# Top-2 selection moved into the mixer's batch loop, y matmuls on the tensor engine regrouped, last shared-expert weight split shared between Pool and Vector

A Trainium2 kernel in raw Bass, reviewed for correctness before it was run.

## The reference

~~~python
import numpy as np
import jax
import jax.numpy as jnp
def _softmax(x, axis=-1):
    return jax.nn.softmax(x, axis=axis)
def _gelu(x):
    return jax.nn.gelu(x, approximate=True)
def _silu(x):
    return jax.nn.silu(x)
def _sigmoid(x):
    return jax.nn.sigmoid(x)
def _layernorm(x, axis=-1, eps=1e-05):
    m = jnp.mean(x, axis=axis, keepdims=True)
    v = jnp.var(x, axis=axis, keepdims=True)
    return (x - m) / jnp.sqrt(v + eps)
def _scatter_add(tgt, idx, src, axis=0):
    return tgt.at[idx].add(src)
def _segment_sum(src, seg, n):
    return jax.ops.segment_sum(src, seg, n)
kernel_name = 'mk_recurrent_d1_jaxref_r4_7ef1b7'
def setup_inputs(seed: int=0):
    np.random.seed(seed)
    _w = jnp.asarray
    def _L0_attn_setup():
        import jax, jax.numpy as jnp
        import numpy as np
        D_MODEL = 512
        EXPAND = 2
        D_INNER = D_MODEL * EXPAND
        HEAD_DIM = 64
        NHEADS = D_INNER // HEAD_DIM
        D_STATE = 128
        NGROUPS = 1
        D_CONV = 4
        CHUNK = 64
        CONV_DIM = D_INNER + 2 * NGROUPS * D_STATE
        D_IN_PROJ = 2 * D_INNER + 2 * NGROUPS * D_STATE + NHEADS
        EPS = 1e-05
        def segsum(x):
            T = x.shape[-1]
            xc = jnp.cumsum(x, axis=-1)
            diff = xc[..., :, None] - xc[..., None, :]
            mask = jnp.tril(jnp.ones((T, T), dtype=bool))
            return jnp.where(mask, diff, -jnp.inf)
        def causal_conv1d(x, w, b):
            K = w.shape[1]
            L = x.shape[1]
            xp = jnp.pad(x, ((0, 0), (K - 1, 0), (0, 0)))
            y = b[None, None, :]
            for k in range(K):
                y = y + xp[:, k:k + L, :] * w[None, None, :, k]
            return jax.nn.silu(y)
        def ssd_chunked(x, dt, A, B, C, Dskip):
            b, l, h, p = x.shape
            g, n = (B.shape[2], B.shape[3])
            c = l // CHUNK
            xc = x.reshape(b, c, CHUNK, h, p)
            dtc = dt.reshape(b, c, CHUNK, h)
            Bh = jnp.repeat(B.reshape(b, c, CHUNK, g, n), h // g, axis=3)
            Ch = jnp.repeat(C.reshape(b, c, CHUNK, g, n), h // g, axis=3)
            dA = dtc * A[None, None, None, :]
            dAc = jnp.moveaxis(dA, 3, 1)
            A_cumsum = jnp.cumsum(dAc, axis=-1)
            Lmat = jnp.exp(segsum(dAc))
            Y_diag = jnp.einsum('bclhn,bcshn,bhcls,bcsh,bcshp->bclhp', Ch, Bh, Lmat, dtc, xc)
            decay_states = jnp.exp(A_cumsum[..., -1:] - A_cumsum)
            states = jnp.einsum('bclhn,bhcl,bclh,bclhp->bchpn', Bh, decay_states, dtc, xc)
            states = jnp.concatenate([jnp.zeros_like(states[:, :1]), states], axis=1)
            chunk_sums = jnp.pad(A_cumsum[..., -1], ((0, 0), (0, 0), (1, 0)))
            decay_chunk = jnp.exp(segsum(chunk_sums))
            new_states = jnp.einsum('bhzc,bchpn->bzhpn', decay_chunk, states)
            states_prev = new_states[:, :-1]
            state_decay_out = jnp.exp(A_cumsum)
            Y_off = jnp.einsum('bclhn,bchpn,bhcl->bclhp', Ch, states_prev, state_decay_out)
            Y = (Y_diag + Y_off).reshape(b, l, h, p) + x * Dskip[None, None, :, None]
            return Y
        def gated_rmsnorm(y, z, w):
            x = y * jax.nn.silu(z)
            gs = D_INNER // NGROUPS
            xg = x.reshape(x.shape[:-1] + (NGROUPS, gs))
            var = jnp.mean(xg * xg, axis=-1, keepdims=True)
            xg = xg * jax.lax.rsqrt(var + EPS)
            return xg.reshape(x.shape) * w[None, None, :]
        key = jax.random.key(seed)
        ks = jax.random.split(key, 9)
        B, L = (2, 512)
        return {'hidden_states': jax.random.normal(ks[0], (B, L, D_MODEL), jnp.float32), 'W_in': jax.random.normal(ks[1], (D_MODEL, D_IN_PROJ), jnp.float32) * 0.02, 'conv_w': jax.random.normal(ks[2], (CONV_DIM, D_CONV), jnp.float32) * 0.2, 'conv_b': jax.random.normal(ks[3], (CONV_DIM,), jnp.float32) * 0.02, 'A': -jnp.exp(jax.random.normal(ks[4], (NHEADS,), jnp.float32) * 0.5), 'D': jax.random.normal(ks[5], (NHEADS,), jnp.float32) * 0.5, 'dt_bias': jax.random.normal(ks[6], (NHEADS,), jnp.float32) * 0.5, 'norm_w': jnp.ones((D_INNER,), jnp.float32) + jax.random.normal(ks[7], (D_INNER,), jnp.float32) * 0.02, 'W_out': jax.random.normal(ks[8], (D_INNER, D_MODEL), jnp.float32) * 0.02}
    _L0_attn_in = _L0_attn_setup()
    def _L0_ffn_setup():
        import jax, jax.numpy as jnp
        import numpy as np
        H = 512
        I = 352
        E = 8
        TOP_K = 2
        N_SHARED = 2
        IS = N_SHARED * I
        key = jax.random.key(seed)
        ks = jax.random.split(key, 8)
        s_h = 1.0 / np.sqrt(H)
        s_i = 1.0 / np.sqrt(I)
        s_is = 1.0 / np.sqrt(IS)
        return {'hidden_states': jax.random.normal(ks[0], (1, 512, H), jnp.float32), 'gate_w': jax.random.normal(ks[1], (E, H), jnp.float32) * s_h, 'w_gate': jax.random.normal(ks[2], (E, H, I), jnp.float32) * s_h, 'w_up': jax.random.normal(ks[3], (E, H, I), jnp.float32) * s_h, 'w_down': jax.random.normal(ks[4], (E, I, H), jnp.float32) * s_i, 'sw_gate': jax.random.normal(ks[5], (H, IS), jnp.float32) * s_h, 'sw_up': jax.random.normal(ks[6], (H, IS), jnp.float32) * s_h, 'sw_down': jax.random.normal(ks[7], (IS, H), jnp.float32) * s_is}
    _L0_ffn_in = _L0_ffn_setup()
    _d = {'L0_attn_hidden_states': _L0_attn_in['hidden_states'], 'L0_attn_W_in': _L0_attn_in['W_in'], 'L0_attn_conv_w': _L0_attn_in['conv_w'], 'L0_attn_conv_b': _L0_attn_in['conv_b'], 'L0_attn_A': _L0_attn_in['A'], 'L0_attn_D': _L0_attn_in['D'], 'L0_attn_dt_bias': _L0_attn_in['dt_bias'], 'L0_attn_norm_w': _L0_attn_in['norm_w'], 'L0_attn_W_out': _L0_attn_in['W_out'], 'L0_ffn_gate_w': _L0_ffn_in['gate_w'], 'L0_ffn_w_gate': _L0_ffn_in['w_gate'], 'L0_ffn_w_up': _L0_ffn_in['w_up'], 'L0_ffn_w_down': _L0_ffn_in['w_down'], 'L0_ffn_sw_gate': _L0_ffn_in['sw_gate'], 'L0_ffn_sw_up': _L0_ffn_in['sw_up'], 'L0_ffn_sw_down': _L0_ffn_in['sw_down']}
    _x0 = _d['L0_attn_hidden_states']
    _d['L0_attn_hidden_states'] = jax.random.normal(jax.random.fold_in(jax.random.key(seed), 1), (8, 512, 512), dtype=_x0.dtype)
    del _x0
    return _d
def reference(L0_attn_hidden_states, L0_attn_W_in, L0_attn_conv_w, L0_attn_conv_b, L0_attn_A, L0_attn_D, L0_attn_dt_bias, L0_attn_norm_w, L0_attn_W_out, L0_ffn_gate_w, L0_ffn_w_gate, L0_ffn_w_up, L0_ffn_w_down, L0_ffn_sw_gate, L0_ffn_sw_up, L0_ffn_sw_down):
    def _L0_attn_ref(hidden_states, W_in, conv_w, conv_b, A, D, dt_bias, norm_w, W_out):
        import jax, jax.numpy as jnp
        import numpy as np
        D_MODEL = 512
        EXPAND = 2
        D_INNER = D_MODEL * EXPAND
        HEAD_DIM = 64
        NHEADS = D_INNER // HEAD_DIM
        D_STATE = 128
        NGROUPS = 1
        D_CONV = 4
        CHUNK = 64
        CONV_DIM = D_INNER + 2 * NGROUPS * D_STATE
        D_IN_PROJ = 2 * D_INNER + 2 * NGROUPS * D_STATE + NHEADS
        EPS = 1e-05
        def segsum(x):
            T = x.shape[-1]
            xc = jnp.cumsum(x, axis=-1)
            diff = xc[..., :, None] - xc[..., None, :]
            mask = jnp.tril(jnp.ones((T, T), dtype=bool))
            return jnp.where(mask, diff, -jnp.inf)
        def causal_conv1d(x, w, b):
            K = w.shape[1]
            L = x.shape[1]
            xp = jnp.pad(x, ((0, 0), (K - 1, 0), (0, 0)))
            y = b[None, None, :]
            for k in range(K):
                y = y + xp[:, k:k + L, :] * w[None, None, :, k]
            return jax.nn.silu(y)
        def ssd_chunked(x, dt, A, B, C, Dskip):
            b, l, h, p = x.shape
            g, n = (B.shape[2], B.shape[3])
            c = l // CHUNK
            xc = x.reshape(b, c, CHUNK, h, p)
            dtc = dt.reshape(b, c, CHUNK, h)
            Bh = jnp.repeat(B.reshape(b, c, CHUNK, g, n), h // g, axis=3)
            Ch = jnp.repeat(C.reshape(b, c, CHUNK, g, n), h // g, axis=3)
            dA = dtc * A[None, None, None, :]
            dAc = jnp.moveaxis(dA, 3, 1)
            A_cumsum = jnp.cumsum(dAc, axis=-1)
            Lmat = jnp.exp(segsum(dAc))
            Y_diag = jnp.einsum('bclhn,bcshn,bhcls,bcsh,bcshp->bclhp', Ch, Bh, Lmat, dtc, xc)
            decay_states = jnp.exp(A_cumsum[..., -1:] - A_cumsum)
            states = jnp.einsum('bclhn,bhcl,bclh,bclhp->bchpn', Bh, decay_states, dtc, xc)
            states = jnp.concatenate([jnp.zeros_like(states[:, :1]), states], axis=1)
            chunk_sums = jnp.pad(A_cumsum[..., -1], ((0, 0), (0, 0), (1, 0)))
            decay_chunk = jnp.exp(segsum(chunk_sums))
            new_states = jnp.einsum('bhzc,bchpn->bzhpn', decay_chunk, states)
            states_prev = new_states[:, :-1]
            state_decay_out = jnp.exp(A_cumsum)
            Y_off = jnp.einsum('bclhn,bchpn,bhcl->bclhp', Ch, states_prev, state_decay_out)
            Y = (Y_diag + Y_off).reshape(b, l, h, p) + x * Dskip[None, None, :, None]
            return Y
        def gated_rmsnorm(y, z, w):
            x = y * jax.nn.silu(z)
            gs = D_INNER // NGROUPS
            xg = x.reshape(x.shape[:-1] + (NGROUPS, gs))
            var = jnp.mean(xg * xg, axis=-1, keepdims=True)
            xg = xg * jax.lax.rsqrt(var + EPS)
            return xg.reshape(x.shape) * w[None, None, :]
        b, l, _ = hidden_states.shape
        zxbcdt = hidden_states @ W_in
        z = zxbcdt[..., :D_INNER]
        xbc = zxbcdt[..., D_INNER:D_INNER + CONV_DIM]
        dt = zxbcdt[..., D_INNER + CONV_DIM:]
        xbc = causal_conv1d(xbc, conv_w, conv_b)
        x = xbc[..., :D_INNER].reshape(b, l, NHEADS, HEAD_DIM)
        Bs = xbc[..., D_INNER:D_INNER + NGROUPS * D_STATE].reshape(b, l, NGROUPS, D_STATE)
        Cs = xbc[..., D_INNER + NGROUPS * D_STATE:].reshape(b, l, NGROUPS, D_STATE)
        dt = jax.nn.softplus(dt + dt_bias[None, None, :])
        y = ssd_chunked(x, dt, A, Bs, Cs, D).reshape(b, l, D_INNER)
        y = gated_rmsnorm(y, z, norm_w)
        return y @ W_out
    def _L0_ffn_ref(hidden_states, gate_w, w_gate, w_up, w_down, sw_gate, sw_up, sw_down):
        import jax, jax.numpy as jnp
        import numpy as np
        H = 512
        I = 352
        E = 8
        TOP_K = 2
        N_SHARED = 2
        IS = N_SHARED * I
        B, S, _ = hidden_states.shape
        x = hidden_states.reshape(-1, H)
        N = x.shape[0]
        logits = x @ gate_w.T
        scores = jax.nn.softmax(logits, axis=-1)
        topk_w, topk_i = jax.lax.top_k(scores, TOP_K)
        g = jnp.einsum('nh,ehi->eni', x, w_gate)
        u = jnp.einsum('nh,ehi->eni', x, w_up)
        h = jax.nn.silu(g) * u
        eo = jnp.einsum('eni,eih->enh', h, w_down)
        combine = jnp.zeros((N, E), x.dtype).at[jnp.arange(N)[:, None], topk_i].add(topk_w)
        y = jnp.einsum('ne,enh->nh', combine, eo)
        sh = jax.nn.silu(x @ sw_gate) * (x @ sw_up)
        y = y + sh @ sw_down
        return y.reshape(B, S, H)
    x = L0_attn_hidden_states
    xn = _layernorm(x, axis=-1)
    s = _L0_attn_ref(xn, L0_attn_W_in, L0_attn_conv_w, L0_attn_conv_b, L0_attn_A, L0_attn_D, L0_attn_dt_bias, L0_attn_norm_w, L0_attn_W_out)
    g = _silu(_L0_ffn_ref(xn, L0_ffn_gate_w, L0_ffn_w_gate, L0_ffn_w_up, L0_ffn_w_down, L0_ffn_sw_gate, L0_ffn_sw_up, L0_ffn_sw_down))
    x = x + s * g
    return x
_drawn_inputs = setup_inputs
def setup_inputs(seed=0):
    import zlib
    import numpy as np
    out = dict(_drawn_inputs(seed))
    spreads = {}
    factors = {'L0_attn_A': 7.005, 'L0_attn_dt_bias': 6.46, 'L0_attn_norm_w': 8.0}
    for name, (base, spread) in spreads.items():
        noise = np.random.default_rng([zlib.crc32(name.encode()), seed]).standard_normal(out[name].shape)
        drawn = base * np.exp(spread * noise) if base else spread * noise
        out[name] = jnp.asarray(drawn.astype(out[name].dtype))
    for name, factor in factors.items():
        out[name] = (out[name] * factor).astype(out[name].dtype)
    return out
~~~

## The kernel before

This version passed the check below.

Parts that the change does not touch are left out, as marked.

~~~python
from contextlib import ExitStack
import concourse.bass as bass
from concourse import mybir
F32 = mybir.dt.float32
F32R = mybir.dt.float32r
U32 = mybir.dt.uint32
I32 = mybir.dt.int32
ALU = mybir.AluOpType
ACT = mybir.ActivationFunctionType
AX = mybir.AxisListType
P = 128
PARTS = ((0, 0), (0, 1), (1, 0))
class Ring:
    def __init__(self, uses, slots):
        self.at = {}
        self.per_slot = [0] * slots
        for n, name in enumerate(uses):
            self.at[name] = (n % slots, self.per_slot[n % slots])
            self.per_slot[n % slots] += 1
def program(nc, x, W_in, conv_w, conv_b, A, D, dt_bias, norm_w, W_out, gate_w, w_gate, w_up, w_down,
            sw_gate, sw_up, sw_down, out, stop_after=None, sparse=False):
    B, L, H = x.shape
    N = B * L
    KH = H // P
    CONV, TAPS = conv_w.shape
    NHEADS = A.shape[0]
    INNER = norm_w.shape[0]
    HD = INNER // NHEADS
    STATE = (CONV - INNER) // 2
    E, _, I = w_gate.shape
    IS = sw_gate.shape[1]
    ZT, CT = INNER // P, CONV // P
    XT = INNER // P
    C = L // P
    NT = N // P
    HH = NHEADS // 2
    assert STATE == P and L == 512 and H == 512 and NHEADS + E <= P
    TOP = 2
    HALVES = 2
    PAIR = HALVES * P
    MIN_PAIRS = TOP * N // PAIR
    MAX_PAIRS = MIN_PAIRS + E - 1
    FETCH_AHEAD = 2
    NQ = HALVES * (MAX_PAIRS + FETCH_AHEAD)
    assert NQ <= P and TOP == 2
    y_dram = nc.dram_tensor("mixer_y", (B, C, P, XT * P), F32).ap()
    xn_dram = nc.dram_tensor("xn_rows", (N, H), F32).ap()
    eo_dram = nc.dram_tensor("expert_rows", (MAX_PAIRS * PAIR, H), F32).ap()
# ... lines 49 to 52 left out
    outer = ExitStack()
    with outer:
        def keep(name, shape, dt=F32):
            return outer.enter_context(nc.sbuf_tensor(name, shape, dt))
        ident = keep("ident", [P, P])
        upto = keep("upto", [P, P])
        after = keep("after", [P, P])
        ones = keep("ones", [P, P])
        logits = keep("logits", [P, NT, E])
        const_made = outer.enter_context(nc.semaphore("const_made"))
        stage = ExitStack()
        with stage:
            def sb(name, shape, dt=F32):
                return stage.enter_context(nc.sbuf_tensor(name, shape, dt))
            def sem(name):
                return stage.enter_context(nc.semaphore(name))
            w_part = [sb(f"w_in_{p}", [P, KH, INNER + CONV], F32R) for p in ("hi", "lo")]
            dtg_part = [sb(f"w_dtg_{p}", [P, KH, P], F32R) for p in ("hi", "lo")]
            dtg_raw = sb("dtg_raw", [P, KH, P])
            after_r = sb("after_r", [P, P], F32R)
            cw = sb("cw", [P, CT, TAPS])
            cb = sb("cb", [P, CT])
            d_col = sb("d_col", [P, XT])
            a_row = sb("a_row", [P, NHEADS])
            bias_row = sb("bias_row", [P, NHEADS])
            xrow = sb("xrow", [P, C, H])
            xnT = [sb(f"xnT_{p}", [P, KH, L], F32R) for p in ("hi", "lo")]
# ... lines 80 to 82 left out
            nwt = sb("nwt", [P, 3, C])
            acc = sb("acc", [P, 2, 2, L])
            xbc = sb("xbc", [P, CT, L])
            zs = sb("zs", [P, ZT, L])
            dtgT = sb("dtgT", [P, L])
            dt_, dA, dA_lo, dt_in, u, w1, ln_w, tmp = [
                sb(n, [P, C, NHEADS]) for n in ("dt", "dA", "dA_lo", "dt_in", "u", "w1", "ln_w", "dt_tmp")]
            dA_hi = sb("dA_hi", [P, C, NHEADS], F32R)
            nothing = sb("nothing", [P, 8])
            ex = sb("ex", [P, 3, C, NHEADS])
            seg_rhs = [sb(f"seg_rhs_{p}", [P, 2, HH, P], F32R) for p in ("hi", "lo")]
            decay = sb("decay", [P, 2, HH, P])
            cbm = sb("cbm", [P, P])
            btok = sb("btok", [P, P])
            xdt = sb("xdt", [P, INNER])
            xdec = sb("xdec", [P, INNER])
            state = sb("state", [P, INNER])
            yoff = sb("yoff", [P, INNER])
            ybuf = sb("ybuf", [P, 2, XT, P])
            psS = stage.enter_context(nc.psum_tensor("psS", [P, 2, 512], F32))
            psD = stage.enter_context(nc.psum_tensor("psD", [P, 3, 1024], F32))
# ... lines 104 to 106 left out
            PAIRS = (ZT + CT) // 2
            FRONT_AT = PAIRS - 2
# ... lines 109 to 149 left out
            seg_lo = sem("seg_lo")
            cbm_done = sem("cbm_done")
            m_done = sem("m_done")
            xdec_done = sem("xdec_done")
            state_scaled = sem("state_scaled")
            y_done = sem("y_done")
            y_stored = [sem("y0_stored"), sem("y1_stored")]
            own = sem("own")
            XP = CT // 2
            OWN = 33
            NPARAM = 4 + P // HD
            WC = 576
            NW = (INNER + CONV) // WC
            w_raw = [xbc[:, 5 * i:5 * i + 5, :].rearrange("p t l -> p (t l)")[:, 0:KH * WC]
                     .rearrange("p (k n) -> p k n", k=KH) for i in range(2)]
            w_cols = W_in.rearrange("(k p) n -> p k n", p=P)
            W_ORDER = [*range(INNER // WC, NW), *range(INNER // WC)]
            def w_slice(n):
                return slice(W_ORDER[n] * WC, (W_ORDER[n] + 1) * WC)
            def w_needed(end):
                return 3 + max(W_ORDER.index((end - 1) // WC), W_ORDER.index((end - 2 * P) // WC))
            def ps(name):
                k, slot, _ = where[name]
                return (psS if k == "S" else psD)[:, slot, :]
            def is_full(name):
                k, slot, _ = where[name]
# ... lines 176 to 185 left out
            def wait_taken(e, b, name):
                k, slot, n = where[name]
                e.wait_ge(taken[k][slot], b * rings[k].per_slot[slot] + n + 2)
            def by_head(row, n=HD):
                return row.unsqueeze(2).to_broadcast([P, row.shape[1], n])
            def heads(flat):
# ... lines 192 to 194 left out
            def _(pool):
                g = nc.gpsimd
                g.memset(ident[:, :], 0.0).then_inc(const_made, 1)
                g.memset(ones[:, :], 1.0).then_inc(const_made, 1)
                g.memset(dtg_raw[:, :, :], 0.0).then_inc(const_made, 1)
# ... lines 200 to 208 left out
                with pool.Fori(0, B) as b:
# ... lines 210 to 218 left out
                    for c in range(C - 1):
# ... lines 220 to 226 left out
                        if c:
                            wait_full(pool, b, f"off{c}")
                            g.tensor_tensor(heads(state[:, :]), heads(state[:, :]), by_head(ex[:, 2, c]),
                                            ALU.mult).then_inc(state_scaled, 1)
                        masked(c + 1)
            @block.sync
            def _(sp):
                with nc.allow_non_contiguous_dma(reason="small parameter tables"):
                    sp.dma_start(xrow[:, :, :], x_tok[0]).then_inc(x_loaded, 16)
                    for n in range(2):
                        sp.dma_start(w_raw[n], w_cols[:, :, w_slice(n)]).then_inc(w_loaded[n], 16)
                for n in range(2, NW):
                    sp.wait_ge(w_lo, n + 1)
                    sp.dma_start(w_raw[n % 2], w_cols[:, :, w_slice(n)]).then_inc(w_loaded[n % 2], 16)
                sp.wait_ge(zeros_made, 1)
                spare = eo_dram[MIN_PAIRS * PAIR:, :].rearrange("(a p r) n -> a p (r n)", a=2, p=P)
# ... lines 243 to 258 left out
            def _(pe):
# ... lines 260 to 279 left out
                with pe.Fori(0, B) as b:
# ... lines 281 to 336 left out
                    for c in range(C):
                        cols = slice(c * P, (c + 1) * P)
                        if c:
                            wait_taken(pe, b, f"new{c - 1}")
                            wait_room(pe, b, f"off{c}")
                            for q in range(2):
                                ins = t.matmul(ps(f"off{c}")[:, q * 512:(q + 1) * 512], xbc[:, XT + 1, cols],
                                               state[:, q * 512:(q + 1) * 512], start=True, stop=True)
                            ins.then_inc(is_full(f"off{c}"), 1)
                        if c + 1 < C:
                            wait_taken(pe, b, f"cb{c}")
                            pe.wait_ge(xdec_done, b * (C - 1) + c + 1)
                            wait_room(pe, b, f"new{c}")
                            for q in range(2):
                                ins = t.matmul(ps(f"new{c}")[:, q * 512:(q + 1) * 512], btok[:, :],
                                               xdec[:, q * 512:(q + 1) * 512], start=True, stop=True)
                            ins.then_inc(is_full(f"new{c}"), 1)
                        else:
                            turn_next(c)
                        wait_room(pe, b, f"y{c}")
                        wait_taken(pe, b, f"xt{c}")
                        for half in range(2):
                            pe.wait_ge(m_done, b * 2 * C + 2 * c + half + 1)
                            for j in range(half * XT // 2, (half + 1) * XT // 2):
                                for i in range(P // HD):
                                    h = j * (P // HD) + i
                                    ins = t.matmul(ps(f"y{c}")[i * HD:(i + 1) * HD, j * P:(j + 1) * P],
                                                   xdt[:, h * HD:(h + 1) * HD], decay[:, half, h % HH, :],
                                                   start=True, stop=(c == 0), skip_group_check=True)
                                if c:
                                    if j == 0:
                                        wait_taken(pe, b, f"off{c}")
                                    ins = t.matmul(ps(f"y{c}")[:, j * P:(j + 1) * P],
                                                   yoff[:, j * P:(j + 1) * P], ident[:, :],
                                                   start=False, stop=True, skip_group_check=True)
                        ins.then_inc(is_full(f"y{c}"), 1)
                        if c + 1 < C:
                            front(c + 1)
                        if c + 1 < C:
                            turn_next(c)
            @block.scalar
            def _(act):
                s = nc.scalar
                with nc.allow_non_contiguous_dma(reason="small parameter tables"):
                    act.wait_ge(const_made, 3)
                    act.dma_start(dtg_raw[:, :, 0:NHEADS], w_cols[:, :, INNER + CONV:]).then_inc(dtg_loaded, 16)
                    for k in range(KH):
                        act.dma_start(dtg_raw[:, k, NHEADS:NHEADS + E],
                                      gate_w[:, k * P:(k + 1) * P].rearrange("e p -> p e")).then_inc(dtg_loaded, 16)
                    act.dma_start(bias_row[:, :], dt_bias.partition_broadcast(P)).then_inc(param_loaded, 16)
                    act.dma_start(cw[:, :, :], conv_w.rearrange("(t p) k -> p t k", p=P)).then_inc(param_loaded, 16)
                    act.dma_start(cb[:, :], conv_b.rearrange("(t p) -> p t", p=P)).then_inc(param_loaded, 16)
                    act.dma_start(a_row[:, :], A.partition_broadcast(P)).then_inc(param_loaded, 16)
                    for i in range(P // HD):
                        act.dma_start(d_col[i * HD:(i + 1) * HD, :],
                                      D.rearrange("(j i) -> i j", i=P // HD)[i].partition_broadcast(HD)
                                      ).then_inc(param_loaded, 16)
                act.wait_ge(dtg_loaded, 16 * (1 + KH))
                s.activation(dtg_part[0][:, :, :], dtg_raw[:, :, :], ACT.Copy).then_inc(w_hi, 1)
                for k in range(KH):
                    act.wait_ge(xn0_full, k + 1)
                    s.activation(xnT[0][:, k, :], psS[:, k % 2, :], ACT.Copy).then_inc(xnT_hi, 1)
                for n in range(NW):
                    act.wait_ge(w_loaded[n % 2], 16 * (n // 2 + 1))
                    s.activation(w_part[0][:, :, w_slice(n)], w_raw[n % 2], ACT.Copy).then_inc(w_hi, 1)
                act.wait_ge(param_loaded, 16 * NPARAM)
                with act.Fori(0, B) as b:
# ... lines 404 to 418 left out
                    def exponents():
                        wait_full(act, b, "sums")
                        s.activation(ex[:, :, :, :].rearrange("p a c h -> p (a c h)"),
                                     ps("sums")[:, 0:3 * C * NHEADS], ACT.Exp).then_inc(is_taken("sums"), 1)
                    def front(c):
                        wait_full(act, b, f"cb{c}")
# ... lines 425 to 472 left out
            def _(dve):
# ... lines 474 to 506 left out
                for k in range(KH):
                    dve.wait_ge(xnT_hi, k + 1)
                    v.tensor_tensor(xnT[1][:, k, :], psS[:, k % 2, :], xnT[0][:, k, :].bitcast(F32),
                                    ALU.subtract).then_inc(xnT_lo, 1)
                dve.wait_ge(w_hi, 1)
                v.tensor_tensor(dtg_part[1][:, :, :], dtg_raw[:, :, :], dtg_part[0][:, :, :].bitcast(F32),
                                ALU.subtract).then_inc(w_lo, 1)
                dve.wait_ge(const_made, 6)
                v.tensor_copy(after_r[:, :], after[:, :]).then_inc(w_lo, 1)
                for n in range(NW):
                    dve.wait_ge(w_hi, n + 2)
                    cols = w_slice(n)
                    v.tensor_tensor(w_part[1][:, :, cols], w_raw[n % 2], w_part[0][:, :, cols].bitcast(F32),
                                    ALU.subtract).then_inc(w_lo, 1)
                dve.wait_ge(param_loaded, 16 * NPARAM)
                before_loop = n_own[0]
                with dve.Fori(0, B) as b:
# ... lines 524 to 537 left out
                    def turned(c):
                        dve.wait_ge(xnT_hi, b * KH + KH + c + 1)
                        v.tensor_tensor(xnT[1][:, c, :], ps(f"xn{c}"), xnT[0][:, c, :].bitcast(F32),
                                        ALU.subtract).then_inc(xnT_lo, 1)
                        dve.wait_ge(xnT_lo, b * KH + KH + c + 1)
                        v.memset(nothing[:, 7:8], 0.0).then_inc(is_taken(f"xn{c}"), 1)
                    wait_full(dve, b, "dtt")
                    got = ps("dtt").rearrange("p (c n) -> p c n", n=P)
                    v.tensor_copy(logits[:, bass.ds(b * C, C), :], got[:, :, NHEADS:NHEADS + E])
                    v.tensor_tensor(dt_in[:, :, :], got[:, :, 0:NHEADS],
                                    bias_row[:, :].unsqueeze(1).to_broadcast([P, C, NHEADS]), ALU.add
                                    ).then_inc(is_taken("dtt"), 1)
                    wait_taken(dve, b, "dtt")
                    v.scalar_tensor_tensor(out=tmp[:, :, :], in0=dt_in[:, :, :], scalar=-1.0, in1=dt_in[:, :, :],
                                           op0=ALU.mult, op1=ALU.min).then_inc(dt_neg, 1)
                    conv_pair(0)
                    dve.wait_ge(dt_exp, b + 1)
                    v.tensor_scalar(w1[:, :, :], u[:, :, :], 1.0, None, ALU.add).then_inc(dt_one, 1)
                    conv_pair(1)
                    v.reciprocal(dA[:, :, :], w1[:, :, :])
                    then_read(v.tensor_scalar(tmp[:, :, :], w1[:, :, :], -1.0, None, ALU.add))
                    then_read(v.tensor_tensor(tmp[:, :, :], u[:, :, :], tmp[:, :, :], ALU.subtract))
                    then_read(v.tensor_tensor(tmp[:, :, :], tmp[:, :, :], dA[:, :, :], ALU.mult))
                    dve.wait_ge(dt_ln, b + 1)
                    then_read(v.tensor_tensor(tmp[:, :, :], tmp[:, :, :], ln_w[:, :, :], ALU.add))
                    then_read(v.scalar_tensor_tensor(out=dt_[:, :, :], in0=dt_in[:, :, :], scalar=0.0,
                                                     in1=tmp[:, :, :], op0=ALU.max, op1=ALU.add))
                    then_read(v.tensor_tensor(dA[:, :, :], dt_[:, :, :],
                                              a_row[:, :].unsqueeze(1).to_broadcast([P, C, NHEADS]), ALU.mult))
                    then_read(v.tensor_copy(dA_hi[:, :, :], dA[:, :, :]))
                    v.tensor_tensor(dA_lo[:, :, :], dA[:, :, :], dA_hi[:, :, :].bitcast(F32), ALU.subtract
# ... lines 569 to 571 left out
                    def state_part(c):
                        wait_full(dve, b, f"off{c}")
                        if c == 1:
                            wait_taken(dve, b, "sums")
                        v.tensor_tensor(heads(yoff[:, :]), heads(ps(f"off{c}")), by_head(ex[:, 0, c]), ALU.mult
                                        ).then_inc(is_taken(f"off{c}"), 1)
                    def gate_y(c):
                        wait_taken(dve, b, f"y{c}")
                        y = ybuf[:, c % 2]
                        v.tensor_tensor(y, y, zs[:, :, c * P:(c + 1) * P], ALU.mult).then_inc(y_done, 1)
                    def front(c):
# ... lines 583 to 585 left out
                        if c:
                            wait_full(dve, b, f"y{c - 1}")
                            dve.wait_ge(xdec_done, b * (C - 1) + c)
                        v.tensor_tensor(heads(xdt[:, :]), heads(ps(f"xt{c}")), by_head(dt_[:, c]), ALU.mult
                                        ).then_inc(is_taken(f"xt{c}"), 1)
                        for half in range(2):
                            if half and c:
                                state_part(c)
                            wait_taken(dve, b, f"seg{c}{half}")
                            if not half:
                                dve.wait_ge(cbm_done, b * C + c + 1)
                            v.tensor_tensor(decay[:, half], decay[:, half],
                                            cbm[:, :].unsqueeze(1).to_broadcast([P, HH, P]), ALU.mult
                                            ).then_inc(m_done, 1)
                    front(0)
                    layernorm(b + 2)
                    for c in range(C):
                        if c + 1 < C:
                            if c:
                                dve.wait_ge(state_scaled, b * (C - 2) + c)
                            wait_full(dve, b, f"new{c}")
                            if c:
                                ins = v.tensor_tensor(state[:, :], ps(f"new{c}"), state[:, :], ALU.add)
                            else:
                                ins = v.tensor_copy(state[:, :], ps(f"new{c}"))
                            ins.then_inc(is_taken(f"new{c}"), 1)
# ... lines 612 to 617 left out
                        dve.wait_ge(y_stored[c % 2], (b * (C // 2) + c // 2 + 1) * 16)
                        for j in range(XT):
                            ins = v.scalar_tensor_tensor(out=ybuf[:, c % 2, j, :], in0=xbc[:, j, c * P:(c + 1) * P],
                                                         scalar=d_col[:, j:j + 1],
# ... lines 622 to 634 left out
        KI = -(-I // P)
        GU = KH * 2 * I
        WS = GU + KI * H
        SL = IS // I
        FULL_COLS = GU + (I // P) * H
        REST = I - (I // P) * P
        DVE_COLS = FULL_COLS // 2 // 16 * 16
        WE_PIECES = ((slice(0, P), slice(0, FULL_COLS)), (slice(0, REST), slice(FULL_COLS, WS)))
        WE_SHARES = (((slice(0, P), slice(0, DVE_COLS)),), ((slice(0, P), slice(DVE_COLS, FULL_COLS)), WE_PIECES[1]))
# ... lines 644 to 646 left out
        we = [[experts_weights.enter_context(nc.sbuf_tensor(f"we_{p}{i}", [P, WS], F32R)) for p in ("hi", "lo")]
              for i in range(2)]
        we_raw = experts_weights.enter_context(nc.sbuf_tensor("we_raw", [P, WS], F32))
# ... lines 650 to 662 left out
        with stage:
            def sb(name, shape, dt=F32):
                return stage.enter_context(nc.sbuf_tensor(name, shape, dt))
            def sem(name):
                return stage.enter_context(nc.semaphore(name))
            GROUP = 8
            NG = TOP * NT // GROUP
            iota_e = sb("iota_e", [P, E])
            iota_q = sb("iota_q", [P, P])
            token_id = sb("token_id", [P, NT])
            best = sb("best", [P, NT, 8])
            best_at = sb("best_at", [P, NT, 8], U32)
            choice = sb("choice", [P, TOP, NT])
            picked = [sb(f"picked_{k}", [P, E, NT]) for k in range(TOP)]
            either = sb("either", [P, E, NT])
            shifted = sb("shifted", [P, NT, E])
            total = sb("total", [P, NT])
            one_row = sb("one_row", [P, E * NT])
            tile_sum = sb("tile_sum", [P, E, NT])
            before = sb("before", [P, E, NT])
            upto_sum = sb("upto_sum", [P, E, NT])
            pairs = sb("pairs", [P, E])
            pair_end = sb("pair_end", [P, E + 1])
            base = sb("base", [P, E, NT])
            rows = sb("rows", [P, TOP, NT])
            tile_q = sb("tile_q", [P, TOP, NT])
            tile_r = sb("tile_r", [P, TOP, NT])
            hot_r = sb("hot_r", [P, 2, GROUP, P], F32R)
            hot_q = sb("hot_q", [P, 2, GROUP, NQ], F32R)
            psR = stage.enter_context(nc.psum_tensor("psR", [P, 3, 512], F32))
# ... lines 693 to 701 left out
            w_in = [sem(f"r_w{n}_loaded") for n in range(SL + 1)]
            w_hi = sem("r_w_hi")
            w_lo = sem("r_w_lo")
            w_sets = [(we[0][0][:, :], we[0][1][:, :])] + [(ws[0][:, n, :], ws[1][:, n, :]) for n in range(SL)]
            w_raw = [sb("r_w_raw", [P, WS]), we_raw]
            ROUND = 12582912.0
            block = stage.enter_context(nc.Block())
            @block.gpsimd
            def _(pool):
                g = nc.gpsimd
                g.iota(iota_e[:, :], pattern=[[1, E]], base=0, channel_multiplier=0,
                       allow_small_or_imprecise_dtypes=True).then_inc(iotas, 1)
                g.iota(iota_q[:, :], pattern=[[1, P]], base=0, channel_multiplier=0,
                       allow_small_or_imprecise_dtypes=True).then_inc(iotas, 1)
                g.iota(token_id[:, :], pattern=[[P, NT]], base=0, channel_multiplier=1,
                       allow_small_or_imprecise_dtypes=True).then_inc(iotas, 1)
                for n, (hi, lo) in enumerate(w_sets):
                    pool.wait_ge(w_hi, n + 1)
                    for rows, cols in WE_PIECES:
                        ins = g.tensor_tensor(lo[rows, cols], w_raw[n % 2][rows, cols],
                                              hi[rows, cols].bitcast(F32), ALU.subtract)
                    ins.then_inc(w_lo, 1)
                pool.wait_ge(w_lo, len(w_sets))
            @block.sync
            def _(sp):
                load_expert(sp, w_raw[0], 0, w_in[0])
                for n in range(SL):
                    cols = slice(n * I, (n + 1) * I)
                    if n:
                        sp.wait_ge(w_lo, n)
                    load_weights(sp, w_raw[(n + 1) % 2], sw_gate[:, cols], sw_up[:, cols], sw_down[cols, :],
                                 w_in[n + 1])
            @block.scalar
            def _(act):
                s = nc.scalar
                act.wait_ge(shifted_done, 1)
                s.activation(shifted[:, :, :], shifted[:, :, :], ACT.Exp).then_inc(exp_done, 1)
                for n, (hi, lo) in enumerate(w_sets):
                    act.wait_ge(w_in[n], 64)
                    for rows, cols in WE_PIECES:
                        ins = s.activation(hi[rows, cols], w_raw[n % 2][rows, cols], ACT.Copy)
                    ins.then_inc(w_hi, 1)
            @block.tensor
            def _(pe):
                t = nc.tensor
                pe.wait_ge(picks, 1)
                flat = either[:, :, :].rearrange("p e t -> p (e t)")
                t.matmul(psR[:, 0, 0:E * NT], upto[:, :], flat, start=True, stop=True)
                t.matmul(psR[:, 1, 0:E * NT], ones[:, :], flat, start=True, stop=True).then_inc(counted, 1)
                for n in range(NG):
                    pe.wait_ge(hot, n + 1)
# ... lines 753 to 755 left out
                    ins.then_inc(placed, 1)
            @block.vector
            def _(dve):
                v = nc.vector
                n_own = [0]
                def then_read(ins):
                    n_own[0] += 1
                    ins.then_inc(own, 1)
                    dve.wait_ge(own, n_own[0])
                for t in range(NT):
                    ins = v.max(best[:, t, :], logits[:, t, :])
                then_read(ins)
                v.tensor_tensor(shifted[:, :, :], logits[:, :, :], best[:, :, 0:1].to_broadcast([P, NT, E]),
                                ALU.subtract).then_inc(shifted_done, 1)
                for t in range(NT):
                    ins = v.max_index(best_at[:, t, :], best[:, t, :], logits[:, t, :])
                v.memset(one_row[:, :], 1.0)
                then_read(ins)
                then_read(v.tensor_copy(choice[:, :, :], best_at[:, :, 0:TOP].rearrange("p t k -> p k t")))
                dve.wait_ge(iotas, 3)
                for k in range(TOP):
                    ins = v.tensor_tensor(picked[k][:, :, :], iota_e[:, :].unsqueeze(2).to_broadcast([P, E, NT]),
                                          choice[:, k].unsqueeze(1).to_broadcast([P, E, NT]), ALU.is_equal)
                then_read(ins)
                v.tensor_tensor(either[:, :, :], picked[0][:, :, :], picked[1][:, :, :], ALU.add).then_inc(picks, 1)
                dve.wait_ge(exp_done, 1)
                then_read(v.tensor_reduce(total[:, :], shifted[:, :, :], AX.X, ALU.add))
                then_read(v.reciprocal(weight[0][:, :], total[:, :]))
                then_read(v.tensor_tensor(base[:, :, :], picked[1][:, :, :],
                                          shifted[:, :, :].rearrange("p t e -> p e t"), ALU.mult))
                then_read(v.tensor_reduce(weight[1][:, :], base[:, :, :].rearrange("p e t -> p t e"), AX.X, ALU.add))
                then_read(v.tensor_tensor(weight[1][:, :], weight[1][:, :], weight[0][:, :], ALU.mult))
# ... lines 788 to 790 left out
                then_read(v.tensor_tensor_scan(flat[1], one_row[:, :], flat[0], 0.0, ALU.mult, ALU.add))
                then_read(v.tensor_tensor(flat[2], flat[1], flat[0], ALU.subtract))
                then_read(v.tensor_tensor(pairs[:, :], upto_sum[:, :, NT - 1], before[:, :, 0], ALU.subtract))
                then_read(v.tensor_scalar(pairs[:, :], pairs[:, :], 1.0 / PAIR, 0.5 - 0.5 / PAIR, ALU.mult, ALU.add))
                then_read(v.tensor_scalar(pairs[:, :], pairs[:, :], ROUND, None, ALU.add))
# ... lines 796 to 812 left out
                then_read(ins)
                for k in range(TOP):
                    v.tensor_copy(row_of[k][:, :], rows[:, k])
                then_read(v.tensor_scalar(tile_q[:, :, :], rows[:, :, :], 1.0 / P, 0.5 / P - 0.5, ALU.mult, ALU.add))
# ... lines 817 to 820 left out
                for n in range(NG):
                    if n >= 2:
                        dve.wait_ge(placed, n - 1)
                    k, t = divmod(n * GROUP, NT)
                    ts = slice(t, t + GROUP)
                    v.tensor_tensor(hot_r[:, n % 2], iota_q[:, :].unsqueeze(1).to_broadcast([P, GROUP, P]),
                                    tile_r[:, k, ts].unsqueeze(2).to_broadcast([P, GROUP, P]), ALU.is_equal)
                    then_read(v.tensor_tensor(
                        hot_q[:, n % 2], iota_q[:, 0:NQ].unsqueeze(1).to_broadcast([P, GROUP, NQ]),
                        tile_q[:, k, ts].unsqueeze(2).to_broadcast([P, GROUP, NQ]), ALU.is_equal))
                    v.tensor_tensor(hot_q[:, n % 2], hot_q[:, n % 2].bitcast(F32),
                                    token_id[:, ts].unsqueeze(2).to_broadcast([P, GROUP, NQ]), ALU.mult
                                    ).then_inc(hot, 1)
                dve.wait_ge(placed, NG)
                v.tensor_copy(token_of[:, :], psR[:, 2, 0:NQ])
        if stop_after == "R":
            dbg = outer.enter_context(nc.semaphore("dbg"))
            d = {}
            for nm, tt, dt in (("weight0", weight[0], F32), ("weight1", weight[1], F32), ("row0", row_of[0], U32),
                               ("row1", row_of[1], U32), ("token_of", token_of, U32), ("fp", first_pair, I32),
):
                d[nm] = nc.dram_tensor("dbg_" + nm, (P, tt[:, :].shape[1]), dt).ap()
            with nc.Block() as blk2:
# ... lines 844 to 851 left out
        with stage:
            def sb(name, shape, dt=F32):
                return stage.enter_context(nc.sbuf_tensor(name, shape, dt))
            def sem(name):
                return stage.enter_context(nc.semaphore(name))
# ... lines 857 to 865 left out
            psT = stage.enter_context(nc.psum_tensor("psT", [P, HALVES, 512], F32))
            psG = stage.enter_context(nc.psum_tensor("psG", [P, KI, 2, 256], F32))
            psO = stage.enter_context(nc.psum_tensor("psO", [P, HALVES, 512], F32))
# ... lines 869 to 911 left out
            def _(pool):
# ... lines 913 to 917 left out
                def fetch(pair):
                    for h in range(HALVES):
                        n = pair * HALVES + h
                        pool.wait_ge(xsT_full, n + 1)
                        g.tensor_copy(which[h][:, :], token_of[:, bass.ds(n, 1)]).then_inc(which_done, 1)
                        pool.wait_ge(which_done, n + 1)
                        g.tensor_tensor(tick[:, :], tick[:, :], tick[:, :], ALU.add)
# ... lines 925 to 1028 left out
            def _(dve):
# ... lines 1030 to 1039 left out
                def turned(pair, h):
                    dve.wait_ge(xsT_hi, pair * HALVES + h + 1)
                    cols = slice(h * P, (h + 1) * P)
                    v.tensor_tensor(xsT[1][:, :, cols], psT[:, h, :].rearrange("p (k n) -> p k n", n=P),
                                    xsT[0][:, :, cols].bitcast(F32), ALU.subtract).then_inc(xsT_lo, 1)
                def product(pair, j):
                    rows = k_rows(j)
# ... lines 1047 to 1050 left out
                def hidden(pair, j):
                    rows = k_rows(j)
                    dve.wait_ge(hid_hi, pair * KI + j + 1)
                    v.tensor_tensor(hidT[1][0:rows, j, :], hid[0:rows, j, :], hidT[0][0:rows, j, :].bitcast(F32),
                                    ALU.subtract).then_inc(hid_lo, 1)
                def tile_pair(pair, slot):
                    product(pair, 0)
# ... lines 1058 to 1070 left out
        with stage:
            def sb(name, shape, dt=F32):
                return stage.enter_context(nc.sbuf_tensor(name, shape, dt))
            def sem(name):
                return stage.enter_context(nc.semaphore(name))
            NJ = SL * KI
# ... lines 1077 to 1097 left out
            psT = stage.enter_context(nc.psum_tensor("c_psT", [P, 512], F32))
            psG = stage.enter_context(nc.psum_tensor("c_psG", [P, 2, 2, 512], F32))
            psM = stage.enter_context(nc.psum_tensor("psM", [P, 512], F32))
            psY = stage.enter_context(nc.psum_tensor("psY", [P, 512], F32))
            psQ = stage.enter_context(nc.psum_tensor("psQ", [P, C, P], F32))
# ... lines 1103 to 1139 left out
            OWN = 14
# ... lines 1141 to 1175 left out
            def _(pool):
# ... lines 1177 to 1180 left out
                g.tensor_tensor(wo[1][:, :, :], room[:, :, :], wo[0][:, :, :].bitcast(F32),
                                ALU.subtract).then_inc(wo_lo, 1)
                pool.wait_ge(wo_lo, 1)
                with pool.Fori(0, NT // 2) as two:
                    for i in range(2):
                        n = two * 2 + i
                        pool.wait_ge(moe_done, n + 1)
                        for k in range(TOP):
                            g.tensor_copy(which[i][k][:, :], row_of[k][:, bass.ds(n, 1)]).then_inc(which_done, 1)
                        pool.wait_ge(which_done, n * TOP + TOP)
                        g.tensor_tensor(tick[:, :], tick[:, :], tick[:, :], ALU.add)
                        for k in range(TOP):
# ... lines 1193 to 1311 left out
            def _(dve):
# ... lines 1313 to 1329 left out
                with dve.Fori(0, B) as b:
                    n_own = [0]
                    def then_read(ins):
                        n_own[0] += 1
                        ins.then_inc(own, 1)
                        dve.wait_ge(own, b * OWN + n_own[0])
                    def product(j):
                        rows = k_rows(j % KI)
# ... lines 1338 to 1341 left out
                    def hidden(j):
                        rows = k_rows(j % KI)
                        dve.wait_ge(hid_hi, b * NJ + j + 1)
                        v.tensor_tensor(hidT[1][0:rows, j, :], hid[0:rows, j % 2, :],
                                        hidT[0][0:rows, j, :].bitcast(F32), ALU.subtract).then_inc(hid_lo, 1)
                    def reduce_squares(t):
                        dve.wait_ge(ysq_done, b * C + t + 1)
# ... lines 1349 to 1407 left out
_INPUTS = ["hidden_states", "W_in", "conv_w", "conv_b", "A", "D", "dt_bias", "norm_w", "W_out"]
_FFN = ["gate_w", "w_gate", "w_up", "w_down", "sw_gate", "sw_up", "sw_down"]
def kernel(**inputs):
# ... lines 1411 to 1416 left out
    for name in names:
        a = np.ascontiguousarray(inputs[name])
        arrays[name + "_dram"] = a
        args.append(nc.dram_tensor(name + "_dram", a.shape, mybir.dt.from_np(a.dtype), kind="ExternalInput").ap())
    out = nc.dram_tensor("out_dram", inputs["L0_attn_hidden_states"].shape, F32, kind="ExternalOutput").ap()
# ... lines 1422 to 1425 left out
~~~

## The change

The change shortens the routing stage by finding each token's top two experts while the mixer loop runs, with `choice` and `top` kept across stages. On the tensor engine the intra-chunk products of all sixteen heads are issued first and the `yoff` terms are added in one run afterwards, so the wait for `off{c}` no longer sits between head products. The low part of the last weight set in the routing stage is divided between Pool and Vector by `WE_SHARES`, so that neither engine holds up the end of the block.

~~~diff
--- before.py
+++ after.py
@@ -58,8 +58,10 @@
         upto = keep("upto", [P, P])
         after = keep("after", [P, P])
         ones = keep("ones", [P, P])
         logits = keep("logits", [P, NT, E])
+        choice = keep("choice", [P, 2, NT])
+        top = keep("top", [P, NT])
         const_made = outer.enter_context(nc.semaphore("const_made"))
         stage = ExitStack()
         with stage:
             def sb(name, shape, dt=F32):
@@ -88,8 +90,11 @@
             dt_, dA, dA_lo, dt_in, u, w1, ln_w, tmp = [
                 sb(n, [P, C, NHEADS]) for n in ("dt", "dA", "dA_lo", "dt_in", "u", "w1", "ln_w", "dt_tmp")]
             dA_hi = sb("dA_hi", [P, C, NHEADS], F32R)
             nothing = sb("nothing", [P, 8])
+            logits_b = sb("logits_b", [P, C, E])
+            best_b = sb("best_b", [P, C, 8])
+            best_at_b = sb("best_at_b", [P, C, 8], U32)
             ex = sb("ex", [P, 3, C, NHEADS])
             seg_rhs = [sb(f"seg_rhs_{p}", [P, 2, HH, P], F32R) for p in ("hi", "lo")]
             decay = sb("decay", [P, 2, HH, P])
             cbm = sb("cbm", [P, P])
@@ -155,9 +160,9 @@
             y_done = sem("y_done")
             y_stored = [sem("y0_stored"), sem("y1_stored")]
             own = sem("own")
             XP = CT // 2
-            OWN = 33
+            OWN = 35
             NPARAM = 4 + P // HD
             WC = 576
             NW = (INNER + CONV) // WC
             w_raw = [xbc[:, 5 * i:5 * i + 5, :].rearrange("p t l -> p (t l)")[:, 0:KH * WC]
@@ -356,20 +361,20 @@
                         wait_room(pe, b, f"y{c}")
                         wait_taken(pe, b, f"xt{c}")
                         for half in range(2):
                             pe.wait_ge(m_done, b * 2 * C + 2 * c + half + 1)
-                            for j in range(half * XT // 2, (half + 1) * XT // 2):
-                                for i in range(P // HD):
-                                    h = j * (P // HD) + i
-                                    ins = t.matmul(ps(f"y{c}")[i * HD:(i + 1) * HD, j * P:(j + 1) * P],
-                                                   xdt[:, h * HD:(h + 1) * HD], decay[:, half, h % HH, :],
-                                                   start=True, stop=(c == 0), skip_group_check=True)
-                                if c:
-                                    if j == 0:
-                                        wait_taken(pe, b, f"off{c}")
-                                    ins = t.matmul(ps(f"y{c}")[:, j * P:(j + 1) * P],
-                                                   yoff[:, j * P:(j + 1) * P], ident[:, :],
-                                                   start=False, stop=True, skip_group_check=True)
+                            for i in range(HH):
+                                h = half * HH + i
+                                j, q = divmod(h, P // HD)
+                                ins = t.matmul(ps(f"y{c}")[q * HD:(q + 1) * HD, j * P:(j + 1) * P],
+                                               xdt[:, h * HD:(h + 1) * HD], decay[:, half, i, :],
+                                               start=True, stop=(c == 0), skip_group_check=True)
+                        if c:
+                            wait_taken(pe, b, f"off{c}")
+                            for j in range(XT):
+                                ins = t.matmul(ps(f"y{c}")[:, j * P:(j + 1) * P],
+                                               yoff[:, j * P:(j + 1) * P], ident[:, :],
+                                               start=False, stop=True, skip_group_check=True)
                         ins.then_inc(is_full(f"y{c}"), 1)
                         if c + 1 < C:
                             front(c + 1)
                         if c + 1 < C:
@@ -543,8 +548,9 @@
                         v.memset(nothing[:, 7:8], 0.0).then_inc(is_taken(f"xn{c}"), 1)
                     wait_full(dve, b, "dtt")
                     got = ps("dtt").rearrange("p (c n) -> p c n", n=P)
                     v.tensor_copy(logits[:, bass.ds(b * C, C), :], got[:, :, NHEADS:NHEADS + E])
+                    v.tensor_copy(logits_b[:, :, :], got[:, :, NHEADS:NHEADS + E])
                     v.tensor_tensor(dt_in[:, :, :], got[:, :, 0:NHEADS],
                                     bias_row[:, :].unsqueeze(1).to_broadcast([P, C, NHEADS]), ALU.add
                                     ).then_inc(is_taken("dtt"), 1)
                     wait_taken(dve, b, "dtt")
@@ -598,8 +604,16 @@
                                             cbm[:, :].unsqueeze(1).to_broadcast([P, HH, P]), ALU.mult
                                             ).then_inc(m_done, 1)
                     front(0)
                     layernorm(b + 2)
+                    for c in range(C):
+                        ins = v.max(best_b[:, c, :], logits_b[:, c, :])
+                    then_read(ins)
+                    for c in range(C):
+                        ins = v.max_index(best_at_b[:, c, :], best_b[:, c, :], logits_b[:, c, :])
+                    then_read(ins)
+                    v.tensor_copy(choice[:, :, bass.ds(b * C, C)], best_at_b[:, :, 0:2].rearrange("p t k -> p k t"))
+                    v.tensor_copy(top[:, bass.ds(b * C, C)], best_b[:, :, 0])
                     for c in range(C):
                         if c + 1 < C:
                             if c:
                                 dve.wait_ge(state_scaled, b * (C - 2) + c)
@@ -669,11 +683,8 @@
             NG = TOP * NT // GROUP
             iota_e = sb("iota_e", [P, E])
             iota_q = sb("iota_q", [P, P])
             token_id = sb("token_id", [P, NT])
-            best = sb("best", [P, NT, 8])
-            best_at = sb("best_at", [P, NT, 8], U32)
-            choice = sb("choice", [P, TOP, NT])
             picked = [sb(f"picked_{k}", [P, E, NT]) for k in range(TOP)]
             either = sb("either", [P, E, NT])
             shifted = sb("shifted", [P, NT, E])
             total = sb("total", [P, NT])
@@ -716,9 +727,9 @@
                 g.iota(token_id[:, :], pattern=[[P, NT]], base=0, channel_multiplier=1,
                        allow_small_or_imprecise_dtypes=True).then_inc(iotas, 1)
                 for n, (hi, lo) in enumerate(w_sets):
                     pool.wait_ge(w_hi, n + 1)
-                    for rows, cols in WE_PIECES:
+                    for rows, cols in WE_SHARES[1] if n + 1 == len(w_sets) else WE_PIECES:
                         ins = g.tensor_tensor(lo[rows, cols], w_raw[n % 2][rows, cols],
                                               hi[rows, cols].bitcast(F32), ALU.subtract)
                     ins.then_inc(w_lo, 1)
                 pool.wait_ge(w_lo, len(w_sets))
@@ -761,18 +772,11 @@
                 def then_read(ins):
                     n_own[0] += 1
                     ins.then_inc(own, 1)
                     dve.wait_ge(own, n_own[0])
-                for t in range(NT):
-                    ins = v.max(best[:, t, :], logits[:, t, :])
-                then_read(ins)
-                v.tensor_tensor(shifted[:, :, :], logits[:, :, :], best[:, :, 0:1].to_broadcast([P, NT, E]),
+                v.tensor_tensor(shifted[:, :, :], logits[:, :, :], top[:, :].unsqueeze(2).to_broadcast([P, NT, E]),
                                 ALU.subtract).then_inc(shifted_done, 1)
-                for t in range(NT):
-                    ins = v.max_index(best_at[:, t, :], best[:, t, :], logits[:, t, :])
                 v.memset(one_row[:, :], 1.0)
-                then_read(ins)
-                then_read(v.tensor_copy(choice[:, :, :], best_at[:, :, 0:TOP].rearrange("p t k -> p k t")))
                 dve.wait_ge(iotas, 3)
                 for k in range(TOP):
                     ins = v.tensor_tensor(picked[k][:, :, :], iota_e[:, :].unsqueeze(2).to_broadcast([P, E, NT]),
                                           choice[:, k].unsqueeze(1).to_broadcast([P, E, NT]), ALU.is_equal)
@@ -830,8 +834,12 @@
                         tile_q[:, k, ts].unsqueeze(2).to_broadcast([P, GROUP, NQ]), ALU.is_equal))
                     v.tensor_tensor(hot_q[:, n % 2], hot_q[:, n % 2].bitcast(F32),
                                     token_id[:, ts].unsqueeze(2).to_broadcast([P, GROUP, NQ]), ALU.mult
                                     ).then_inc(hot, 1)
+                dve.wait_ge(w_hi, len(w_sets))
+                for part, cols in WE_SHARES[0]:
+                    v.tensor_tensor(w_sets[-1][1][part, cols], w_raw[(len(w_sets) - 1) % 2][part, cols],
+                                    w_sets[-1][0][part, cols].bitcast(F32), ALU.subtract)
                 dve.wait_ge(placed, NG)
                 v.tensor_copy(token_of[:, :], psR[:, 2, 0:NQ])
         if stop_after == "R":
             dbg = outer.enter_context(nc.semaphore("dbg"))
~~~

## The check

The check is the build for the chip, then a run in the instruction-level simulator with its race detector on. The run must end, and the outputs must be finite and agree with the reference within bounds. The ways it can end:

A. it passes
B. a data race: two accesses to the same memory (SBUF, PSUM or DRAM) that nothing orders, a PSUM bank conflict among them
C. a semaphore race: a wait that different increments can meet, or an increment or clear that is not ordered with a wait and can change what the wait sees
D. deadlock or hang: instructions wait on each other for ever, whether the build finds the cycle, the simulator stops, or the run times out
E. NaN or inf turns up in an output or on the way
F. wrong values: finite, but they differ from the reference by more than the check allows
G. a read of memory that was never written or still holds another tile's data, or an access out of bounds
H. the build refuses the kernel: no space, an operand or instruction that the hardware rules do not allow, or a check of the builder such as low-precision accumulation
I. the chip stops the program with an error

## The review, before the run

**PSUM accumulation of `y{c}` (least trusted).** NHEADS=16, HD=64, HH=8 and XT=8. A `y{c}` slot is 1024 fp32 columns of `psD`, which is two 2 KiB banks. Column tiles j=0..3 lie in the first bank and j=4..7 in the second.

Every head product is issued with `start=True`. The PSUM page of the Trainium skill says such a matmul clears the written bits of the whole 2 KiB bank on each quadrant it writes. It leaves the data in place and then sets only its own columns' bits. A later matmul without the flag adds where the bit is set and overwrites where it is clear.

The old order ran, for one j, the two heads (partitions 0–63 and 64–127) and then at once the `yoff` matmul with `start=False`. The bits of tile j were still set, so it added. The next j cleared those bits, but tile j was already finished.

The new order runs all heads first:
- Heads 0 and 1 set the bits of tile 0.
- Heads 2 and 3 clear the bank on both partition halves and set tile 1 only.
- After head 7, only tile 3 has bits in bank one. After head 15, only tile 7 has bits in bank two.

The loop with `start=False, stop=True` then reaches j=0, finds clear bits and overwrites. The same happens for j=1, 2, 4, 5 and 6, and only j=3 and j=7 add. For c=1..3, twelve of the sixteen heads therefore lose the intra-chunk product and keep only `yoff`. Chunk 0 has no second term and stays right.

`skip_group_check=True` silences the group check. No unwritten byte is read, so the numbers stay finite.

**Size of the error.** B and C entries are about 0.1, so C·B over 128 states is about 0.1. With dt of a few units, the lost term is some tenths of x, against a skip term of about 0.5x. The gated norm and the factor 8 on `norm_w` carry it into an `s*g` of order one. That is far above rounding.

**PE waits.** `wait_taken(pe, b, f"off{c}")` now follows both `m_done` waits. Vector runs `state_part(c)` before the second `m_done`, and the `off{c}` matmuls were issued earlier on PE, so no cycle arises. `yoff` is overwritten only after `wait_full(dve, b, f"y{c - 1}")`. Safe.

**Selection in the loop.** `logits_b` is copied from PSUM before the instruction that increments `is_taken("dtt")`, and Vector waits on that, so slot release and the later read are ordered. `v.max` → `then_read` → `max_index` → `then_read` → copies is ordered. Two new `then_read` calls match `OWN` going from 33 to 35, so `own` stays aligned over all 8 trips. Reuse of `best_b`, `best_at_b` and `logits_b` in the next trip comes after many Vector waits.

**Indices.** The `choice` copy is [P,2,4] on both sides, and the `top` copy is [P,4] on both sides. Eight trips of C=4 fill NT=32. The U32 to F32 conversion is as before.

**Routing stage.** `top` and `choice` come from the earlier block. The broadcast of `top` has the same shape as the old `best[:, :, 0:1]`. `one_row` is followed by several `then_read` waits before the scan reads it.

**Weight split.** There are SL+1=3 sets, so the last uses `w_raw[0]` and is never reloaded. Vector waits `w_hi` ≥ 3, which only the scalar engine increments. `DVE_COLS`=1920 of `FULL_COLS`=3840. Vector takes columns 0–1919, and Pool takes 1920–3839 plus the 96-row rest: disjoint and complete. The loop variable `part` does not shadow the tile `rows`. Both Vector inputs start at partition 0. The low part is consumed only in later blocks.

**Space.** The mixer stage adds 768 bytes per partition. The visible tensors come to about 204 KiB against about 208 KiB usable. This is tight, and a few declarations are not shown.

Chances: A 4, B 1, C 1, D 1, E 1, F 89, G 1, H 2, I 0.

Forecast: F.

## The result

The version gave wrong values.

~~~text
output 0 (8, 512, 512): relative error 2.758e-01 (under 2e-2 is asked for); farthest at (6, 187, 352): -15.14798355102539 for 8.2976713180542
~~~

## The repair

A later version passed the same check. Against the failing version:

~~~diff
--- before.py
+++ after.py
@@ -361,19 +361,19 @@
                         wait_room(pe, b, f"y{c}")
                         wait_taken(pe, b, f"xt{c}")
                         for half in range(2):
                             pe.wait_ge(m_done, b * 2 * C + 2 * c + half + 1)
                             for i in range(HH):
                                 h = half * HH + i
                                 j, q = divmod(h, P // HD)
                                 ins = t.matmul(ps(f"y{c}")[q * HD:(q + 1) * HD, j * P:(j + 1) * P],
                                                xdt[:, h * HD:(h + 1) * HD], decay[:, half, i, :],
-                                               start=True, stop=(c == 0), skip_group_check=True)
+                                               start=(j % 4 == 0), stop=(c == 0), skip_group_check=True)
                         if c:
                             wait_taken(pe, b, f"off{c}")
                             for j in range(XT):
                                 ins = t.matmul(ps(f"y{c}")[:, j * P:(j + 1) * P],
                                                yoff[:, j * P:(j + 1) * P], ident[:, :],
                                                start=False, stop=True, skip_group_check=True)
                         ins.then_inc(is_full(f"y{c}"), 1)
                         if c + 1 < C:
                             front(c + 1)
~~~

## Why

**The fault.** The regrouped loop in the tensor engine's block issues every head product of `y{c}` with `start=True, stop=(c == 0)`. It issues the `yoff` products, with `start=False`, only after both halves are finished. A `start=True` matmul clears the written bits of its whole 2 KiB bank on the quadrants it writes, not just those of its own columns. The data stays in place. A later matmul without the flag adds where the bit is set and overwrites where it is clear.

**The banks.** `psD` has slots of 1024 fp32, so `ps(f"y{c}")` is two banks. Column tiles j=0..3 lie in the first and j=4..7 in the second. The sixteen heads give two per tile: q=0 writes partitions 0–63 and q=1 writes partitions 64–127.

**The order of events for c ≥ 1:**
1. Heads 0 and 1 clear the first bank and set the bits of tile 0.
2. Heads 2 and 3 clear the bank again on the same partitions and set tile 1 only.
3. After head 7 only tile 3 has its bits set. After head 15 only tile 7 has its bits set in the second bank.
4. The loop `for j in range(XT):` adds `yoff` with `start=False`. It overwrites tiles 0, 1, 2, 4, 5 and 6 and adds only at tiles 3 and 7.

Twelve of the sixteen heads thus lose the intra-chunk term in chunks 1 to 3, which is 9/16 of the entries of `y`. Chunk 0 has no second term and stays right. The lost values are replaced by `yoff`, which is finite, so the only symptom is a wrong number. The output projection `W_out` mixes all heads into every output column. The farthest element is token 187, which lies in chunk 1 and so fits this account. `skip_group_check=True` is on both calls, and no group check stopped the program.

The earlier version used the same flags but issued the `yoff` product straight after the two heads of the same tile, while that tile's bits were still set. The next tile's clear came after the sum was complete.

**The repair.** One expression changes: `start=(j % 4 == 0)`. Only the heads of tiles 0 and 4 now clear. Head 0 clears the first bank on partitions 0–63 and head 1 on partitions 64–127. Heads 8 and 9 do the same for the second bank. The products of tiles 1, 2, 3, 5, 6 and 7 find clear bits, overwrite whatever the slot held before, and set their own bits. Nothing clears them before the `yoff` loop, so all eight tiles add. For chunk 0 the same rule gives plain overwrites.

This cures the arithmetic and silences no check. The repaired version passed with `logits_b`, the in-loop `v.max`/`v.max_index`, `choice`, `top`, `OWN = 35` and `WE_SHARES` all unchanged, so those lines have nothing to do with the failure.

**What stays open.** The message gives one overall error and one element. It does not show the split by chunk or head, and the figure 2.758e-01 cannot be derived from the code. Restoring the old interleaved order on top of the other edits should also work; that is not run.

## On a chip

Yes: the Trainium skill's PSUM page reports, as measured on trn2, that one group's clearing matmul makes another group's next accumulating matmul overwrite its partial sum, with no error raised. The chip would then return wrong numbers silently, as the simulator did. This version was not run on a chip.

## The review in hindsight

The review forecast F and named the cause. The deciding step was to write down which bits survive the regrouped loop: "After head 7, only tile 3 has bits in bank one. After head 15, only tile 7 has bits in bank two." That rested on two counts taken from the code, the 1024-column slot as two banks of four tiles and the 64-partition split of the heads. From there the `start=False` products could only overwrite six tiles of eight, which is the loss the repair removes.

The review also explained why the old order worked, so the same flags in the passing version did not count as proof that the new order was safe.

The items it closed as safe (the `own` count, `choice` and `top`, the weight split) are all unchanged in the version that passed. Its 768 new bytes are the growth of what is allocated while the mixer stage runs: 384 in the stage itself, and 384 for `choice` and `top`, which are declared with `keep` and stay allocated through the later stages.

## What to carry to other kernels

When matmuls into one PSUM bank are reordered, list for each bank and quadrant which columns still have their written bits set just before each accumulating matmul. The start flag clears bits for the whole bank, so flags that are right when each column tile is finished at once can become wrong when several tiles share a bank and all first terms are issued before all second terms. The repair here puts the start flag only on the first matmul into each bank on each set of quadrants, and lets the others find clear bits and overwrite. Before using that order elsewhere, check that the first matmul covers all the quadrants that the others write, and that groups sharing a quadrant use disjoint columns, since on trn2 the partitions of a quadrant share one bit per column. Where a group check is skipped, this count has to be made by hand, because the result can be finite, and then only a comparison with a reference shows the loss.
